# Mask additions on the tensor engine run two items ahead, with the scalar engine's relu order and the superblock hand-over rearranged to match

A Trainium2 kernel in raw Bass, reviewed for correctness before it was run.

## The reference

~~~python
import numpy as np
import jax
import jax.numpy as jnp
def _softmax(x, axis=-1):
    return jax.nn.softmax(x, axis=axis)
def _gelu(x):
    return jax.nn.gelu(x, approximate=True)
def _silu(x):
    return jax.nn.silu(x)
def _sigmoid(x):
    return jax.nn.sigmoid(x)
def _layernorm(x, axis=-1, eps=1e-5):
    m = jnp.mean(x, axis=axis, keepdims=True)
    v = jnp.var(x, axis=axis, keepdims=True)
    return (x - m) / jnp.sqrt(v + eps)
def _scatter_add(tgt, idx, src, axis=0):
    return tgt.at[idx].add(src)
def _segment_sum(src, seg, n):
    return jax.ops.segment_sum(src, seg, n)
kernel_name = 'mk_adj_resnorm_d1_adj_64_b69400'
def setup_inputs(seed: int = 0):
    np.random.seed(seed)
    _w = jnp.asarray
    def _rec_inputs():
        import jax
        import jax.numpy as jnp
        _gk = jax.random.key(seed)
        x = -9.806e-05 + 1 * jax.random.normal(jax.random.fold_in(_gk, 1), (8192, 64), jnp.float32)
        _a = jax.random.bernoulli(jax.random.fold_in(_gk, 2), 0.000488281, (8192, 8192))
        _a = jnp.logical_or(_a, jnp.swapaxes(_a, -1, -2))
        _a = jnp.logical_or(_a, jnp.eye(8192, dtype=bool))
        adj = _a.astype(jnp.int32)
        return x, adj
    x, adj = _rec_inputs()
    def _L0_gnn_setup():
        import jax, jax.numpy as jnp
        import numpy as np
        ALPHA = 0.2
        NEG_BIG = -9000000000000000.0
        key = jax.random.key(seed)
        k1, k2, k3, k4, k5 = jax.random.split(key, 5)
        N, M, F_in, F_out = (8192, 8192, 64, 64)
        item_embs = jax.random.normal(k1, (N, F_in), dtype=jnp.float32)
        entity_embs = jax.random.normal(k2, (M, F_in), dtype=jnp.float32)
        adj = jax.random.randint(k3, (N, M), 0, 2, dtype=jnp.int32)
        W = jax.random.normal(k4, (F_in, F_out), dtype=jnp.float32)
        a = jax.random.normal(k5, (2 * F_out, 1), dtype=jnp.float32)
        return {'item_embs': item_embs, 'entity_embs': entity_embs, 'adj': adj, 'W': W, 'a': a}
    _L0_gnn_all = _L0_gnn_setup()
    _L0_gnn_in = {k: v for k, v in _L0_gnn_all.items() if k in ('entity_embs', 'W', 'a', )}
    del _L0_gnn_all
    return {
        "x": x,
        "adj": adj,
        "L0_gnn_entity_embs": _L0_gnn_in["entity_embs"],
        "L0_gnn_W": _L0_gnn_in["W"],
        "L0_gnn_a": _L0_gnn_in["a"],
    }
def reference(x, adj, L0_gnn_entity_embs, L0_gnn_W, L0_gnn_a):
    import jax
    import jax.numpy as jnp
    def _L0_gnn_ref(item_embs, entity_embs, adj, W, a):
        import jax, jax.numpy as jnp
        import numpy as np
        ALPHA = 0.2
        NEG_BIG = -9000000000000000.0
        F_out = W.shape[1]
        Wh = item_embs @ W
        We = entity_embs @ W
        a1 = a[:F_out, 0]
        a2 = a[F_out:, 0]
        scores = (Wh @ a1)[:, None] + (We @ a2)[None, :]
        e = jnp.where(scores > 0, scores, ALPHA * scores)
        e = jnp.where(adj > 0, e, NEG_BIG)
        attention = jax.nn.softmax(e, axis=1)
        entity_emb_weighted = attention @ entity_embs
        h_prime = entity_emb_weighted + item_embs
        return jax.nn.elu(h_prime)
    x = _layernorm(x + _L0_gnn_ref(x, L0_gnn_entity_embs, adj, L0_gnn_W, L0_gnn_a), axis=-1)
    return x
_drawn_inputs = setup_inputs
def setup_inputs(seed=0):
    import zlib
    import numpy as np
    out = dict(_drawn_inputs(seed))
    spreads = {}
    factors = {}
    for name, (base, spread) in spreads.items():
        noise = np.random.default_rng([zlib.crc32(name.encode()), seed]).standard_normal(out[name].shape)
        drawn = base * np.exp(spread * noise) if base else spread * noise
        out[name] = jnp.asarray(drawn.astype(out[name].dtype))
    for name, factor in factors.items():
        out[name] = (out[name] * factor).astype(out[name].dtype)
    return out
~~~

## The kernel before

This version passed the check below.

~~~python
from contextlib import ExitStack
import concourse.bass as bass
from concourse import mybir
ALU = mybir.AluOpType
ACT = mybir.ActivationFunctionType
AX_X = mybir.AxisListType.X
F32 = mybir.dt.float32
BF16 = mybir.dt.bfloat16
I32 = mybir.dt.int32
P = 128
ROWS_PER_SB = 512
RB = ROWS_PER_SB // P
GROUP_COLS = 2048
GT = GROUP_COLS // P
SLOTS = 6
EDGE = 2.0 ** -64
FROM_EDGE = 2.0 ** 64
NO_MAX = -3.0e38
ALPHA = 0.2
EPS = 1e-5
LEAD = 5
X_BUFS = 3
CYCLE = 3
ORDER = "ADADAADADA"
ITEMS = []
for _kind in ORDER:
    _first = sum(2 if k == "A" else 1 for k, _, _ in ITEMS)
    ITEMS.append((_kind, _first, sum(1 for k, _, _ in ITEMS if k == _kind)))
NI = len(ITEMS)
NA = ORDER.count("A")
ND = ORDER.count("D")
assert 2 * NA + ND == GT and NA % 2 == 0 and ND == RB
D_AT = [i for i, (k, _, _) in enumerate(ITEMS) if k == "D"]
SPREAD_S_AT, CLEAR_AT = 1, 8
def item_before(kind, nth, back):
    count = NA if kind == "A" else ND
    wrapped = (nth - back) % count
    where = [i for i, (k, _, q) in enumerate(ITEMS) if k == kind and q == wrapped][0]
    return where + NI * ((nth - back) // count)
def build_gat_layer(nc, x, adj, ent, W, a, out):
    N, M = adj.shape
    F = W.shape[0]
    FA = F + 1
    JT = M // P
    G = M // GROUP_COLS
    SB = N // ROWS_PER_SB
    assert W.shape[1] == F and N == SB * ROWS_PER_SB and M == G * GROUP_COLS
    with ExitStack() as ctx:
        def sb_t(name, shape, dt=F32):
            return ctx.enter_context(nc.sbuf_tensor(name, shape, dt))
        def sem(name):
            return ctx.enter_context(nc.semaphore(name))
        adj_in = sb_t("adj_in", [P, RB, GROUP_COLS], I32)
        mask = sb_t("mask", [P, SLOTS, RB, GROUP_COLS], BF16)
        t_row = sb_t("t_row", [P, M], BF16)
        ent_aug = sb_t("ent_aug", [P, JT, FA])
        probs_a = sb_t("probs_a", [P, 2, 2 * ROWS_PER_SB])
        probs_d = sb_t("probs_d", [P, 2, ROWS_PER_SB])
        s_row = sb_t("s_row", [P, 2, ROWS_PER_SB])
        x_sb = sb_t("x_sb", [P, X_BUFS, RB, F])
        t_col = sb_t("t_col", [P, JT])
        t_hi = sb_t("t_hi", [P, JT])
        t_lo = sb_t("t_lo", [P, JT])
        t_below = sb_t("t_below", [P, JT])
        t_ends_part = sb_t("t_ends_part", [P, 2])
        t_ends_col = sb_t("t_ends_col", [2, 1])
        t_ends_diag = sb_t("t_ends_diag", [2, 2])
        t_ends = sb_t("t_ends", [P, 2])
        t_ref = sb_t("t_ref", [P, 1])
        t_least = sb_t("t_least", [P, 1])
        t_shift = sb_t("t_shift", [P, 1])
        ident = sb_t("ident", [P, P])
        ident_bf = sb_t("ident_bf", [P, P], BF16)
        ones = sb_t("ones", [P, P])
        zeros_bf = sb_t("zeros_bf", [P, ROWS_PER_SB], BF16)
        w_in = sb_t("w_in", [F, F])
        w_t = sb_t("w_t", [F, F])
        a_in = sb_t("a_in", [F, 2])
        a_rep = sb_t("a_rep", [F, 2, P])
        wa = sb_t("wa", [P, 2, F])
        ent_sum = sb_t("ent_sum", [P, FA])
        diag = sb_t("diag", [P, 2, ROWS_PER_SB])
        v_diag = sb_t("v_diag", [P, 2, ROWS_PER_SB], BF16)
        s_col = sb_t("s_col", [P, RB])
        t_max_part = sb_t("t_max_part", [P, RB, G])
        t_max = sb_t("t_max", [P, RB])
        top = sb_t("top", [P, RB])
        guard = sb_t("guard", [P, RB])
        v_col = sb_t("v_col", [P, RB])
        no_edge = sb_t("no_edge", [P, 3, RB])
        dot_junk = sb_t("dot_junk", [P, RB, F])
        sums = sb_t("sums", [P, RB, FA])
        inv_den = sb_t("inv_den", [P, RB])
        h = sb_t("h", [P, RB, F])
        h_neg = sb_t("h_neg", [P, RB, F])
        y = sb_t("y", [P, RB, F])
        stat = sb_t("stat", [P, 6, RB])
        rstd_guess = sb_t("rstd_guess", [P, RB])
        minus_half = sb_t("minus_half", [P, RB])
        res = sb_t("res", [P, 2, RB, F])
        z_a = ctx.enter_context(nc.psum_tensor("z_a", [P, 2, 2 * ROWS_PER_SB], F32))
        z_d = ctx.enter_context(nc.psum_tensor("z_d", [P, 2, ROWS_PER_SB], F32))
        acc = ctx.enter_context(nc.psum_tensor("acc", [P, 2, 512], F32))
        small_in = sem("small_in")
        ent_in = sem("ent_in")
        x_in = sem("x_in")
        adj_arrived = [sem(f"adj_arrived{r}") for r in range(RB)]
        pool_done = sem("pool_done")
        consts_made = sem("consts_made")
        setup_pe = sem("setup_pe")
        setup_dve = sem("setup_dve")
        setup_self = sem("setup_self")
        t_diag_made = sem("t_diag_made")
        t_spread = sem("t_spread")
        t_row_made = sem("t_row_made")
        ent_summed = sem("ent_summed")
        banks_marked = sem("banks_marked")
        mask_made = sem("mask_made")
        max_made = sem("max_made")
        guard_made = sem("guard_made")
        s_spread = sem("s_spread")
        s_kept = sem("s_kept")
        s_made = sem("s_made")
        s_diag_made = sem("s_diag_made")
        guard_step = sem("guard_step")
        sums_step = sem("sums_step")
        center_step = sem("center_step")
        normalize_step = sem("normalize_step")
        var_made = sem("var_made")
        rstd_guessed = sem("rstd_guessed")
        z_a_written = sem("z_a_written")
        z_d_written = sem("z_d_written")
        z_masked = sem("z_masked")
        probs_made = sem("probs_made")
        probs_used = sem("probs_used")
        acc_done = sem("acc_done")
        acc_taken = sem("acc_taken")
        h_made = sem("h_made")
        elu_made = sem("elu_made")
        res_made = sem("res_made")
        out_done = sem("out_done")
        res_stored = sem("res_stored")
        x_tiles = x.rearrange("(s r p) f -> s p r f", r=RB, p=P)
        out_tiles = out.rearrange("(s r p) f -> s p r f", r=RB, p=P)
        scratch = mask[:, SLOTS - 1].bitcast(F32)
        scratch = scratch.rearrange("p r c -> p (r c)")[:, 0:JT * F].rearrange("p (t f) -> p t f", f=F)
        T_SPREADS = JT // RB
        assert (CYCLE * G) % SLOTS == 0 and CYCLE % X_BUFS == 0 and (SB - 4) % CYCLE == 0
        block = ctx.enter_context(nc.Block())
        def pick(tensor, index):
            names = " ".join("abc"[:len(tensor.shape) - 2])
            return tensor[:, bass.ds(index, 1)].rearrange(f"p o {names} -> p (o {names[0]}) {names[1:]}"
                                                          if names else "p o -> p o")
        def wait_apart(engine, *waits):
            values = [(signal, engine.to_reg(value)) for signal, value in waits]
            engine.wait_ge(pool_done, 3)
            for signal, value in values:
                engine.wait_ge(signal, value)
        @block.sync
        def _(sp):
            sp.dma_start(w_in[:], W).then_inc(small_in, 16)
            for c in range(2):
                sp.dma_start(a_in[:, c:c + 1], a[c * F:(c + 1) * F, :]).then_inc(small_in, 16)
            sp.dma_start(ent_aug[:, :, 0:F], ent.rearrange("(t p) f -> p t f", p=P)).then_inc(ent_in, 16)
            def load_group(s, g, fresh=False):
                n = s * G + g
                for r in range(RB):
                    if not fresh:
                        sp.wait_ge(max_made, n * RB + (r + 1 - RB))
                    sp.dma_start(adj_in[:, r, :],
                                 adj[bass.ds((s * RB + r) * P, P), bass.ds(g * GROUP_COLS, GROUP_COLS)]
                                 ).then_inc(adj_arrived[r], 16)
            def load_x(s):
                sp.dma_start(pick(x_sb, s % X_BUFS), x_tiles[bass.ds(s, 1)].rearrange("o p r f -> p (o r) f")
                             ).then_inc(x_in, 16)
            load_group(0, 0, fresh=True)
            sp.dma_start(x_sb[:, 0], x_tiles[0]).then_inc(x_in, 16)
            with sp.Fori(1, G) as g:
                load_group(0, g)
            with sp.Fori(1, X_BUFS) as s:
                with sp.Fori(0, G) as g:
                    load_group(s, g)
                wait_apart(sp, (x_in, s * 16))
                load_x(s)
            with sp.Fori(X_BUFS, SB) as s:
                with sp.Fori(0, G) as g:
                    load_group(s, g)
                wait_apart(sp, (x_in, s * 16), (res_made, s - (X_BUFS - 1)))
                load_x(s)
        @block.gpsimd
        def _(pool):
            nc.gpsimd.memset(ident[:], 0.0).then_inc(pool_done, 1)
            nc.gpsimd.memset(minus_half[:], -0.5).then_inc(pool_done, 1)
            pool.wait_ge(pool_done, 2)
            nc.gpsimd.affine_select(out=ident[:], in_=ident[:], compare_op=ALU.not_equal, fill=1.0, base=0,
                                    pattern=[[-1, P]], channel_multiplier=1).then_inc(pool_done, 1)
            pool.sem_inc(res_stored, 1)
            with pool.Fori(0, SB) as s:
                pool.wait_ge(var_made, s + 1)
                nc.gpsimd.tensor_tensor(rstd_guess[:], stat[:, 2, :], minus_half[:], ALU.pow
                                        ).then_inc(rstd_guessed, 1)
                pool.wait_ge(res_made, s + 1)
                pool.dma_start(out_tiles[bass.ds(s, 1)].rearrange("o p r f -> p (o r) f"),
                               pick(res, s % 2)).then_inc(out_done, 16)
                pool.wait_ge(out_done, s * 16 + 16)
                pool.sem_inc(res_stored, 1)
        @block.scalar
        def _(act):
            for q in range(T_SPREADS):
                act.wait_ge(t_spread, q + 1)
                nc.scalar.activation(t_row[:, q * ROWS_PER_SB:(q + 1) * ROWS_PER_SB], z_a[:, q % 2, 0:ROWS_PER_SB],
                                     ACT.Copy).then_inc(t_row_made, 1)
            def leaky(s, g, k):
                _, first, nth = ITEMS[k]
                n = s * G + g
                wait_apart(act, (probs_made, n * NI + (NI + item_before("A", nth, 2) + 1)))
                for u in range(2):
                    ins = nc.scalar.activation(z_a[:, nth % 2, u * ROWS_PER_SB:(u + 1) * ROWS_PER_SB],
                                               pick(s_row, s % 2), ACT.Relu,
                                               bias=t_hi[:, bass.ds(g * GT + (first + u), 1)])
                ins.then_inc(z_a_written, 1)
            def exponential(s, g, k):
                kind, first, nth = ITEMS[k]
                n = s * G + g
                wait_apart(act, (z_masked, n * NI + (SLOTS * NI + k + 1)),
                           (probs_used, n * NI + (NI + item_before(kind, nth, 2) + 1)))
                z, probs = (z_a, probs_a) if kind == "A" else (z_d, probs_d)
                for u in range(2 if kind == "A" else 1):
                    cols = slice(u * ROWS_PER_SB, (u + 1) * ROWS_PER_SB)
                    ins = nc.scalar.activation(probs[:, nth % 2, cols], z[:, nth % 2, cols], ACT.Exp,
                                               bias=t_lo[:, bass.ds(g * GT + (first + u), 1)])
                ins.then_inc(probs_made, 1)
            def group(s, g, following=None):
                for k in range(1, NI):
                    if ITEMS[k][0] == "A":
                        leaky(s, g, k)
                    exponential(s, g, k - 1)
                if following is not None:
                    leaky(*following, 0)
                exponential(s, g, NI - 1)
            def elu(s):
                act.wait_ge(h_made, s + 1)
                nc.scalar.activation(h_neg[:], h_neg[:], ACT.Exp).then_inc(elu_made, 1)
            def superblock(s, first=False, last=False):
                group(s, 0, (s, 1))
                if not first:
                    elu(s - 1)
                with act.Fori(1, G - 1) as g:
                    group(s, g, (s, g + 1))
                if last:
                    group(s, G - 1)
                else:
                    for k in range(1, NI):
                        if ITEMS[k][0] == "A":
                            leaky(s, G - 1, k)
                        exponential(s, G - 1, k - 1)
                    act.wait_ge(s_kept, s + 2)
                    leaky(s + 1, 0, 0)
                    exponential(s, G - 1, NI - 1)
            act.sem_inc(probs_made, NI)
            act.wait_ge(banks_marked, 1)
            act.wait_ge(s_kept, 1)
            leaky(0, 0, 0)
            superblock(0, first=True)
            with act.Fori(1, SB - 1) as s:
                superblock(s)
            superblock(SB - 1, last=True)
            elu(SB - 1)
        @block.tensor
        def _(pe):
            pe.wait_ge(small_in, 48)
            pe.wait_ge(consts_made, 1)
            pe.transpose(acc[0:F, 0, 0:F], w_in[:], ident[0:F, 0:F]).then_inc(setup_pe, 1)
            pe.wait_ge(setup_dve, 1)
            for c in range(2):
                mm = pe.matmul(acc[:, 0, c * F:(c + 1) * F], a_rep[:, c, :], w_t[:], start=True, stop=True)
            mm.then_inc(setup_pe, 1)
            pe.wait_ge(setup_dve, 4)
            pe.transpose(acc[0:2, 1, 0:P], t_ends_part[:], ident[:]).then_inc(setup_pe, 1)
            pe.wait_ge(setup_dve, 6)
            pe.matmul(acc[:, 1, 0:2], ones[0:2, :], t_ends_diag[:], start=True, stop=True).then_inc(setup_pe, 1)
            for q in range(T_SPREADS):
                pe.wait_ge(t_diag_made, q + 1)
                if q >= 2:
                    pe.wait_ge(t_row_made, q - 1)
                pe.matmul(z_a[:, q % 2, 0:ROWS_PER_SB], ones[:], diag[:, q % 2, :], start=True, stop=True
                          ).then_inc(t_spread, 1)
            for t in range(JT):
                mm = pe.matmul(acc[:, 0, 0:FA], ones[:], ent_aug[:, t, :], start=(t == 0), stop=(t == JT - 1))
            mm.then_inc(ent_summed, 1)
            pe.wait_ge(t_row_made, T_SPREADS)
            for half in range(2):
                for b in range(2):
                    pe.matmul(z_a[:, half, b * ROWS_PER_SB:(b + 1) * ROWS_PER_SB], zeros_bf[:, 0:P], zeros_bf[:],
                              start=True, stop=True)
                mm = pe.matmul(z_d[:, half, :], zeros_bf[:, 0:P], zeros_bf[:], start=True, stop=True)
            mm.then_inc(banks_marked, 1)
            def add_mask(s, g, k, parity):
                kind, first, nth = ITEMS[k]
                n = s * G + g
                if kind == "A":
                    pe.wait_ge(z_a_written, n * NA + (nth + 1))
                    banks = [z_a[:, nth % 2, 0:ROWS_PER_SB], z_a[:, nth % 2, ROWS_PER_SB:2 * ROWS_PER_SB]]
                else:
                    pe.wait_ge(z_d_written, n * ND + (nth + 1))
                    banks = [z_d[:, nth % 2, :]]
                slot = pick(mask, n % SLOTS)
                for u, z in enumerate(banks):
                    for r in range(RB):
                        mm = pe.matmul(z[:, r * P:(r + 1) * P], slot[:, r, (first + u) * P:(first + u + 1) * P],
                                       v_diag[:, parity, r * P:(r + 1) * P],
                                       start=False, stop=True, skip_group_check=True)
                mm.then_inc(z_masked, 1)
            def weigh(s, g, k, parity):
                kind, first, nth = ITEMS[k]
                n = s * G + g
                pe.wait_ge(probs_made, n * NI + (NI + k + 1))
                for u in range(2 if kind == "A" else 1):
                    for r in range(RB):
                        c = (u * RB + r) * P
                        lhs = probs_a[:, nth % 2, c:c + P] if kind == "A" else probs_d[:, nth % 2, c:c + P]
                        mm = pe.matmul(acc[:, parity, r * FA:(r + 1) * FA], lhs, pick(ent_aug, g * GT + (first + u)),
                                       start=False, stop=True, skip_group_check=True)
                mm.then_inc(probs_used, 1)
            def spread_s(s, parity):
                pe.wait_ge(s_diag_made, s + 1)
                pe.matmul(acc[:, parity, :], ones[:], diag[:, 0, :], start=True, stop=True).then_inc(s_spread, 1)
            def clear_acc(s, parity):
                pe.wait_ge(s_kept, s + 1)
                pe.matmul(acc[:, parity, 0:RB * FA], zeros_bf[:, 0:P], zeros_bf[:, 0:RB * FA], start=True, stop=True)
            def superblock(s, parity, last=False):
                with pe.Fori(0, G - 1) as g:
                    for k in range(1, NI):
                        add_mask(s, g, k, parity)
                        weigh(s, g, k - 1, parity)
                    add_mask(s, g + 1, 0, parity)
                    weigh(s, g, NI - 1, parity)
                for k in range(1, NI):
                    add_mask(s, G - 1, k, parity)
                    weigh(s, G - 1, k - 1, parity)
                    if not last and k == SPREAD_S_AT:
                        spread_s(s + 1, 1 - parity)
                    if not last and k == CLEAR_AT:
                        clear_acc(s + 1, 1 - parity)
                if not last:
                    pe.wait_ge(guard_made, s + 2)
                    add_mask(s + 1, 0, 0, 1 - parity)
                weigh(s, G - 1, NI - 1, parity)
            pe.sem_inc(z_masked, SLOTS * NI)
            pe.sem_inc(probs_used, NI)
            spread_s(0, 0)
            clear_acc(0, 0)
            pe.wait_ge(guard_made, 1)
            add_mask(0, 0, 0, 0)
            superblock(0, 0)
            with pe.Fori(1, SB - 1, 2) as s:
                superblock(s, 1)
                superblock(s + 1, 0)
            superblock(SB - 1, 1, last=True)
        @block.vector
        def _(dve):
            nc.vector.memset(ones[:], 1.0).then_inc(setup_self, 1)
            nc.vector.memset(zeros_bf[:], 0.0).then_inc(setup_self, 1)
            nc.vector.memset(ent_aug[:, :, F:FA], 1.0).then_inc(setup_self, 1)
            dve.wait_ge(pool_done, 3)
            nc.vector.tensor_copy(ident_bf[:], ident[:]).then_inc(setup_self, 1)
            dve.wait_ge(setup_self, 4)
            dve.sem_inc(consts_made, 1)
            dve.wait_ge(small_in, 48)
            for c in range(2):
                nc.vector.tensor_scalar(a_rep[:, c, :], ones[0:F, :], a_in[:, c:c + 1], None, ALU.mult
                                        ).then_inc(setup_self, 1)
            dve.wait_ge(setup_pe, 1)
            dve.wait_ge(setup_self, 6)
            nc.vector.tensor_copy(w_t[:], acc[0:F, 0, 0:F]).then_inc(setup_dve, 1)
            dve.wait_ge(setup_pe, 2)
            nc.vector.tensor_copy(wa[:].rearrange("p c f -> p (c f)"), acc[:, 0, 0:2 * F]).then_inc(setup_dve, 1)
            dve.wait_ge(ent_in, 16)
            dve.wait_ge(setup_dve, 2)
            nc.vector.tensor_tensor(scratch, ent_aug[:, :, 0:F],
                                    wa[:, 1:2, :].broadcast_to([P, JT, F]), ALU.mult).then_inc(setup_dve, 1)
            dve.wait_ge(setup_dve, 3)
            nc.vector.tensor_reduce(t_col[:], scratch, AX_X, ALU.add).then_inc(setup_self, 1)
            dve.wait_ge(setup_self, 7)
            nc.vector.tensor_scalar(t_hi[:], t_col[:], 1.0 - ALPHA, None, ALU.mult)
            nc.vector.tensor_scalar(t_below[:], t_col[:], -1.0, None, ALU.mult).then_inc(setup_self, 1)
            nc.vector.tensor_reduce(t_ends_part[:, 0:1], t_col[:], AX_X, ALU.max)
            dve.wait_ge(setup_self, 8)
            nc.vector.tensor_reduce(t_ends_part[:, 1:2], t_below[:], AX_X, ALU.max).then_inc(setup_dve, 1)
            dve.wait_ge(setup_pe, 3)
            nc.vector.tensor_reduce(t_ends_col[:], acc[0:2, 1, 0:P], AX_X, ALU.max).then_inc(setup_dve, 1)
            dve.wait_ge(setup_dve, 5)
            nc.vector.tensor_scalar(t_ends_diag[:], ident[0:2, 0:2], t_ends_col[:], None, ALU.mult
                                    ).then_inc(setup_dve, 1)
            dve.wait_ge(setup_pe, 4)
            nc.vector.tensor_copy(t_ends[:], acc[:, 1, 0:2]).then_inc(setup_self, 1)
            dve.wait_ge(setup_self, 9)
            nc.vector.tensor_scalar(t_ref[:], t_ends[:, 0:1], 1.0, None, ALU.add)
            nc.vector.tensor_scalar(t_shift[:], t_ends[:, 1:2], ALPHA, 1.0, ALU.mult, ALU.add).then_inc(setup_self, 1)
            dve.wait_ge(setup_self, 10)
            nc.vector.tensor_scalar(t_below[:], t_col[:], t_ref[:], None, ALU.subtract).then_inc(setup_self, 1)
            nc.vector.tensor_scalar(t_lo[:], t_col[:], ALPHA, t_shift[:], ALU.mult, ALU.add)
            nc.vector.tensor_tensor(t_least[:], t_ends[:, 1:2], t_ref[:], ALU.add).then_inc(setup_self, 1)
            dve.wait_ge(setup_self, 12)
            nc.vector.tensor_scalar(t_least[:], t_least[:], -EDGE, None, ALU.mult).then_inc(setup_self, 1)
            for q in range(T_SPREADS):
                if q >= 2:
                    dve.wait_ge(t_spread, q - 1)
                for c in range(RB):
                    ins = nc.vector.tensor_scalar(diag[:, q % 2, c * P:(c + 1) * P], ident[:],
                                                  t_below[:, RB * q + c:RB * q + c + 1], None, ALU.mult)
                ins.then_inc(t_diag_made, 1)
            dve.wait_ge(ent_summed, 1)
            nc.vector.tensor_copy(ent_sum[:], acc[:, 0, 0:FA]).then_inc(setup_self, 1)
            dve.wait_ge(setup_self, 14)
            dve.wait_ge(t_row_made, T_SPREADS)
            def make_mask(s, phase, g, r):
                n = s * G + g
                dve.wait_ge(adj_arrived[r], n * 16 + 16)
                dve.wait_ge(z_masked, n * NI + NI)
                nc.vector.tensor_scalar(mask[:, (phase * G + g) % SLOTS, r, :], adj_in[:, r, :], 0.0, EDGE,
                                        ALU.is_le, ALU.max).then_inc(mask_made, 1)
            def find_max(s, phase, g, r):
                wait_apart(dve, (mask_made, (s * G + g) * RB + (r + 1)))
                spent = adj_in[:, r, :].bitcast(BF16)[:, 0:GROUP_COLS]
                nc.vector.tensor_tensor_reduce(spent, mask[:, (phase * G + g) % SLOTS, r, :],
                                               t_row[:, g * GROUP_COLS:(g + 1) * GROUP_COLS],
                                               1.0, NO_MAX, ALU.mult, ALU.max,
                                               t_max_part[:, r, g:g + 1]).then_inc(max_made, 1)
            def leaky(s, g, nth, fresh=False):
                first = ITEMS[D_AT[nth]][1]
                if not fresh:
                    dve.wait_ge(probs_made, (s * G + g) * NI + (NI + item_before("D", nth, 2) + 1))
                nc.vector.tensor_scalar(z_d[:, nth % 2, :], pick(s_row, s % 2),
                                        t_hi[:, bass.ds(g * GT + first, 1)], 0.0, ALU.add, ALU.max
                                        ).then_inc(z_d_written, 1)
            def chain(signal, rounds_done, steps):
                taken = []
                def then(ins):
                    taken.append(1)
                    assert len(taken) <= steps
                    ins.then_inc(signal, 1)
                    dve.wait_ge(signal, rounds_done * steps + len(taken))
                return then
            def make_s(s, phase):
                wait_apart(dve, (x_in, s * 16 + 16))
                xs = x_sb[:, phase % X_BUFS]
                for r in range(RB):
                    ins = nc.vector.tensor_tensor_reduce(dot_junk[:, r, :], xs[:, r, :], wa[:, 0, :], 1.0, 0.0,
                                                         ALU.mult, ALU.add, s_col[:, r:r + 1])
                ins.then_inc(s_made, 1)
                dve.wait_ge(s_made, s + 1)
                for r in range(RB):
                    ins = nc.vector.tensor_scalar(diag[:, 0, r * P:(r + 1) * P], ident[:], s_col[:, r:r + 1],
                                                  1.0 - ALPHA, ALU.mult, ALU.mult)
                ins.then_inc(s_diag_made, 1)
            def make_guard(s):
                then = chain(guard_step, s, 6)
                dve.wait_ge(max_made, s * (G * RB) + G * RB)
                then(nc.vector.tensor_reduce(t_max[:], t_max_part[:], AX_X, ALU.max))
                nc.vector.tensor_scalar(pick(no_edge, s % 3), t_max[:], -0.5, None, ALU.is_lt)
                then(nc.vector.tensor_scalar(top[:], t_max[:], t_least[:], FROM_EDGE, ALU.max, ALU.mult))
                then(nc.vector.scalar_tensor_tensor(out=top[:], in0=top[:], scalar=t_ref[:], in1=s_col[:],
                                                    op0=ALU.add, op1=ALU.add))
                then(nc.vector.scalar_tensor_tensor(out=guard[:], in0=top[:], scalar=ALPHA, in1=top[:],
                                                    op0=ALU.mult, op1=ALU.max))
                then(nc.vector.scalar_tensor_tensor(out=v_col[:], in0=s_col[:], scalar=ALPHA, in1=guard[:],
                                                    op0=ALU.mult, op1=ALU.subtract))
                then(nc.vector.tensor_scalar(v_col[:], v_col[:], t_shift[:], -1.0, ALU.subtract, ALU.min))
                for r in range(RB):
                    ins = nc.vector.tensor_scalar(pick(v_diag, s % 2)[:, r * P:(r + 1) * P],
                                                  ident_bf[:], v_col[:, r:r + 1], FROM_EDGE, ALU.mult, ALU.mult)
                ins.then_inc(guard_made, 1)
            def keep_s(s):
                dve.wait_ge(s_spread, s + 1)
                nc.vector.tensor_copy(pick(s_row, s % 2), pick(acc, s % 2)).then_inc(s_kept, 1)
                dve.wait_ge(s_kept, s + 1)
            def take_sums(s):
                then = chain(sums_step, s, 2)
                xs = pick(x_sb, s % X_BUFS)
                ne = pick(no_edge, s % 3)
                acc_rb = pick(acc, s % 2)[:, 0:RB * FA].rearrange("p (r f) -> p r f", r=RB)
                dve.wait_ge(probs_used, s * (G * NI) + (G * NI + NI))
                for r in range(RB):
                    ins = nc.vector.scalar_tensor_tensor(out=sums[:, r, :], in0=ent_sum[:], scalar=ne[:, r:r + 1],
                                                         in1=acc_rb[:, r, :], op0=ALU.mult, op1=ALU.add)
                ins.then_inc(acc_taken, 1)
                dve.wait_ge(acc_taken, s + 1)
                then(nc.vector.reciprocal(inv_den[:], sums[:, :, F]))
                for r in range(RB):
                    ins = nc.vector.scalar_tensor_tensor(out=h[:, r, :], in0=sums[:, r, 0:F], scalar=inv_den[:, r:r + 1],
                                                         in1=xs[:, r, :], op0=ALU.mult, op1=ALU.add)
                then(ins)
                nc.vector.tensor_scalar(h_neg[:], h[:], 0.0, None, ALU.min).then_inc(h_made, 1)
            def center(s):
                then = chain(center_step, s, 6)
                xs = pick(x_sb, s % X_BUFS)
                mean, ss = stat[:, 0, :], stat[:, 1, :]
                then(nc.vector.tensor_scalar(y[:], h[:], 0.0, -1.0, ALU.max, ALU.add))
                then(nc.vector.tensor_tensor(y[:], y[:], xs, ALU.add))
                dve.wait_ge(elu_made, s + 1)
                then(nc.vector.tensor_tensor(y[:], y[:], h_neg[:], ALU.add))
                then(nc.vector.tensor_reduce(ss, y[:], AX_X, ALU.add))
                then(nc.vector.tensor_scalar(mean, ss, 1.0 / F, None, ALU.mult))
                for r in range(RB):
                    ins = nc.vector.tensor_scalar(y[:, r, :], y[:, r, :], mean[:, r:r + 1], None, ALU.subtract)
                then(ins)
            def normalize(s):
                then = chain(normalize_step, s, 5)
                ss, var, half, g2, rstd = (stat[:, q, :] for q in range(1, 6))
                for r in range(RB):
                    ins = nc.vector.tensor_tensor_reduce(dot_junk[:, r, :], y[:, r, :], y[:, r, :], 1.0, 0.0,
                                                         ALU.mult, ALU.add, ss[:, r:r + 1])
                then(ins)
                nc.vector.tensor_scalar(var, ss, 1.0 / F, EPS, ALU.mult, ALU.add).then_inc(var_made, 1)
                dve.wait_ge(rstd_guessed, s + 1)
                then(nc.vector.tensor_tensor(g2, rstd_guess[:], rstd_guess[:], ALU.mult))
                then(nc.vector.tensor_tensor(half, g2, var, ALU.mult))
                then(nc.vector.tensor_scalar(half, half, -0.5, 1.5, ALU.mult, ALU.add))
                then(nc.vector.tensor_tensor(rstd, half, rstd_guess[:], ALU.mult))
                dve.wait_ge(res_stored, s + 1)
                for r in range(RB):
                    ins = nc.vector.tensor_scalar(pick(res, s % 2)[:, r, :], y[:, r, :], rstd[:, r:r + 1], None, ALU.mult)
                ins.then_inc(res_made, 1)
            def group(s, g, made, extra, last=False):
                for r in range(RB):
                    if made:
                        make_mask(*made, r)
                    if r < RB - 2:
                        leaky(s, g, r + 2)
                    elif g < G - 1:
                        leaky(s, g + 1, r - (RB - 2))
                    elif not last:
                        leaky(s + 1, 0, r - (RB - 2))
                    if made:
                        find_max(*made, r)
                    for stage in extra.get((g, r), []):
                        stage()
            def superblock(s, phase, first=False, ahead=2):
                following = (phase + 1) % CYCLE
                extra = {}
                def at(g, r, stage):
                    extra.setdefault((g, r), []).append(stage)
                if not first:
                    at(0, 1, lambda: take_sums(s - 1))
                    at(1, 1, lambda: center(s - 1))
                    at(1, 3, lambda: normalize(s - 1))
                if ahead:
                    at(2, 1, lambda: make_s(s + 1, following))
                    at(2, 3, lambda: make_guard(s + 1))
                    at(3, 1, lambda: keep_s(s + 1))
                for g in range(G):
                    if g < G - 1:
                        made = (s + 1, following, g + 1) if ahead else None
                    else:
                        made = (s + 2, (phase + 2) % CYCLE, 0) if ahead > 1 else None
                    if first and g == 0:
                        group(s, g, (s + 1, following, 0), extra)
                        for r in range(RB):
                            make_mask(*made, r)
                            find_max(*made, r)
                    else:
                        group(s, g, made, extra, last=not ahead)
            for g in range(G):
                for r in range(RB):
                    make_mask(0, 0, g, r)
                    find_max(0, 0, g, r)
            make_s(0, 0)
            make_guard(0)
            keep_s(0)
            for nth in range(2):
                leaky(0, 0, nth, fresh=True)
            superblock(0, 0, first=True)
            with dve.Fori(1, SB - 3, CYCLE) as s:
                for c in range(CYCLE):
                    superblock(s + c, (1 + c) % CYCLE)
            superblock(SB - 3, (SB - 3) % CYCLE)
            superblock(SB - 2, (SB - 2) % CYCLE, ahead=1)
            superblock(SB - 1, (SB - 1) % CYCLE, ahead=0)
            take_sums(SB - 1)
            center(SB - 1)
            normalize(SB - 1)
def kernel(**inputs):
    import numpy as _np
    import concourse.bacc as _bacc
    from concourse.bass_utils import run_bass_kernel_spmd as _run
    names = ["x", "adj", "L0_gnn_entity_embs", "L0_gnn_W", "L0_gnn_a"]
    nc = _bacc.Bacc("TRN2", target_bir_lowering=False, num_devices=1)
    arrays, args = {}, []
    for name in names:
        v = _np.ascontiguousarray(inputs[name])
        arrays[f"in_{name}"] = v
        args.append(nc.dram_tensor(f"in_{name}", v.shape, mybir.dt.from_np(v.dtype), kind="ExternalInput").ap())
    out = nc.dram_tensor("out", inputs["x"].shape, F32, kind="ExternalOutput").ap()
    build_gat_layer(nc, *args, out)
    return _run(nc, [arrays], core_ids=[0]).results[0]["out"]
~~~

## The change

The tensor engine should add masks two items ahead of the weighing matmuls instead of one, so that the scalar engine always finds a masked score bank ready for its exponential. To feed it, the scalar engine issues the relu of the next A item before the exponential of the current A item. The last group of a superblock now uses the same `group` routine, with the `s_kept` wait folded in. The `spread_s` and `clear_acc` positions are renumbered for the new loop index.

~~~diff
--- before.py
+++ after.py
@@ -29,10 +29,12 @@
 NI = len(ITEMS)
 NA = ORDER.count("A")
 ND = ORDER.count("D")
 assert 2 * NA + ND == GT and NA % 2 == 0 and ND == RB
+A_AT = [i for i, (k, _, _) in enumerate(ITEMS) if k == "A"]
 D_AT = [i for i, (k, _, _) in enumerate(ITEMS) if k == "D"]
-SPREAD_S_AT, CLEAR_AT = 1, 8
+SPREAD_S_AT, CLEAR_AT = 0, 7
+AHEAD = 2
 def item_before(kind, nth, back):
     count = NA if kind == "A" else ND
     wrapped = (nth - back) % count
     where = [i for i, (k, _, q) in enumerate(ITEMS) if k == kind and q == wrapped][0]
@@ -229,16 +231,19 @@
                     cols = slice(u * ROWS_PER_SB, (u + 1) * ROWS_PER_SB)
                     ins = nc.scalar.activation(probs[:, nth % 2, cols], z[:, nth % 2, cols], ACT.Exp,
                                                bias=t_lo[:, bass.ds(g * GT + (first + u), 1)])
                 ins.then_inc(probs_made, 1)
-            def group(s, g, following=None):
-                for k in range(1, NI):
+            def group(s, g, following=None, next_rows=False):
+                for k in range(NI):
                     if ITEMS[k][0] == "A":
-                        leaky(s, g, k)
-                    exponential(s, g, k - 1)
-                if following is not None:
-                    leaky(*following, 0)
-                exponential(s, g, NI - 1)
+                        nxt = [i for i in A_AT if i > k]
+                        if nxt:
+                            leaky(s, g, nxt[0])
+                        elif following is not None:
+                            if next_rows:
+                                act.wait_ge(s_kept, s + 2)
+                            leaky(*following, 0)
+                    exponential(s, g, k)
             def elu(s):
                 act.wait_ge(h_made, s + 1)
                 nc.scalar.activation(h_neg[:], h_neg[:], ACT.Exp).then_inc(elu_made, 1)
             def superblock(s, first=False, last=False):
@@ -249,15 +254,9 @@
                     group(s, g, (s, g + 1))
                 if last:
                     group(s, G - 1)
                 else:
-                    for k in range(1, NI):
-                        if ITEMS[k][0] == "A":
-                            leaky(s, G - 1, k)
-                        exponential(s, G - 1, k - 1)
-                    act.wait_ge(s_kept, s + 2)
-                    leaky(s + 1, 0, 0)
-                    exponential(s, G - 1, NI - 1)
+                    group(s, G - 1, (s + 1, 0), next_rows=True)
             act.sem_inc(probs_made, NI)
             act.wait_ge(banks_marked, 1)
             act.wait_ge(s_kept, 1)
             leaky(0, 0, 0)
@@ -329,30 +328,33 @@
                 pe.wait_ge(s_kept, s + 1)
                 pe.matmul(acc[:, parity, 0:RB * FA], zeros_bf[:, 0:P], zeros_bf[:, 0:RB * FA], start=True, stop=True)
             def superblock(s, parity, last=False):
                 with pe.Fori(0, G - 1) as g:
-                    for k in range(1, NI):
-                        add_mask(s, g, k, parity)
-                        weigh(s, g, k - 1, parity)
-                    add_mask(s, g + 1, 0, parity)
-                    weigh(s, g, NI - 1, parity)
-                for k in range(1, NI):
-                    add_mask(s, G - 1, k, parity)
-                    weigh(s, G - 1, k - 1, parity)
+                    for k in range(NI):
+                        if k + AHEAD < NI:
+                            add_mask(s, g, k + AHEAD, parity)
+                        else:
+                            add_mask(s, g + 1, k + AHEAD - NI, parity)
+                        weigh(s, g, k, parity)
+                for k in range(NI):
+                    if k + AHEAD < NI:
+                        add_mask(s, G - 1, k + AHEAD, parity)
+                    elif not last:
+                        if k + AHEAD == NI:
+                            pe.wait_ge(guard_made, s + 2)
+                        add_mask(s + 1, 0, k + AHEAD - NI, 1 - parity)
+                    weigh(s, G - 1, k, parity)
                     if not last and k == SPREAD_S_AT:
                         spread_s(s + 1, 1 - parity)
                     if not last and k == CLEAR_AT:
                         clear_acc(s + 1, 1 - parity)
-                if not last:
-                    pe.wait_ge(guard_made, s + 2)
-                    add_mask(s + 1, 0, 0, 1 - parity)
-                weigh(s, G - 1, NI - 1, parity)
             pe.sem_inc(z_masked, SLOTS * NI)
             pe.sem_inc(probs_used, NI)
             spread_s(0, 0)
             clear_acc(0, 0)
             pe.wait_ge(guard_made, 1)
-            add_mask(0, 0, 0, 0)
+            for k in range(AHEAD):
+                add_mask(0, 0, k, 0)
             superblock(0, 0)
             with pe.Fori(1, SB - 1, 2) as s:
                 superblock(s, 1)
                 superblock(s + 1, 0)
~~~

## The check

The check is the build for the chip, then a run in the instruction-level simulator with its race detector on. The run must end, and the outputs must be finite and agree with the reference within bounds. The ways it can end:

A. it passes
B. a data race: two accesses to the same memory (SBUF, PSUM or DRAM) that nothing orders, a PSUM bank conflict among them
C. a semaphore race: a wait that different increments can meet, or an increment or clear that is not ordered with a wait and can change what the wait sees
D. deadlock or hang: instructions wait on each other for ever, whether the build finds the cycle, the simulator stops, or the run times out
E. NaN or inf turns up in an output or on the way
F. wrong values: finite, but they differ from the reference by more than the check allows
G. a read of memory that was never written or still holds another tile's data, or an access out of bounds
H. the build refuses the kernel: no space, an operand or instruction that the hardware rules do not allow, or a check of the builder such as low-precision accumulation
I. the chip stops the program with an error

## The review, before the run

Items are A at 0, 2, 4, 5, 7, 9 and D at 1, 3, 6, 8, with `NI`=10, `G`=4, `SB`=16. M(j) is `add_mask`, W(j) is `weigh`, E(j) is `exponential` and L(j) is `leaky`, with j running on across groups.

**Deadlock, the largest risk.**
- The tensor queue is now M(k+2), W(k), so M(j) comes before W(j-2).
- The scalar order in a group is L2 E0 E1 L4 E2 E3 L5 E4 L7 E5 E6 L9 E7 E8 L10 E9.
- L(j) waits on E of the A item two back, a distance of 3 or 4. In each case that E is already ahead in scalar program order: L5 on E2, L7 on E4, L10 on E7, L12 on E9.
- One of the tightest cases is L5, which follows E3, while M(5) stands right after W(2). E3 needs M(3), which is three masks earlier, and a D weigh five items back. No cycle results.
- E(i) needs W(i-3) at the nearest, which needs E(i-3) and stands after M(i-1) in the tensor queue. Every chain goes to a lower index.
- D items: the vector engine's L(j) waits on E(j-5), and M(j) stands after W(j-3).

**Group and superblock edge.**
- M(s+1,0,1) is new here and needs `z_d_written` to reach (s+1)*16+1. The vector engine gives it at group 3, r=2, through `leaky(s + 1, 0, r - (RB - 2))`. That is after `keep_s(s+1)` at (3,1), and it waits only on E6 of group 3.
- `keep_s` needs `spread_s`, which is still directly after W(0) of group 3. `clear_acc` is still directly after W(7). The renumbered constants keep both places relative to `weigh`.
- M(s+1,0,0) needs L(s+1,0,0), which needs `s_kept` at s+2 from (3,1). Nothing at (3,1) waits for W8 or W9 of that group.
- `take_sums(s)` needs W(s,3,9), which now follows M(s+1,0,1). That mask's D relu is issued at (s,3,2), before `take_sums` at (s+1,0,1).

**Counts.**
- Prologue M(0), M(1), then ten per group; the last group with `last` adds only items 2 to 9. The total is 640, so `z_masked` ends at 60+640.
- M order equals item order, so the `z_masked`, `z_a_written` and `z_d_written` thresholds keep their meaning.
- First trip: L2 waits for `probs_made` of 10, which the initial `sem_inc` meets. E0 waits for `z_masked` of 61 and `probs_used` of 8, and 10 are preset.

**Races.**
- Mask slots: `make_mask` waits for `n * NI + NI`, which with the 60 preset means all masks of group n-6 are added. Reading earlier only helps.
- Masks and `v_diag` of s+1: `pe.wait_ge(guard_made, s + 2)` at k=8 stands before both early additions. `make_guard` follows all `find_max` calls of s+1, and both calls pass `1 - parity`.
- `v_diag` reuse: the write for s+1 at (s,2,3) comes after `z_masked` waits that cover all of s-1.
- `z_a`: two halves of two banks each. L(j) waits for the exponential that last read its half, and M(j) waits for L(j). `z_d` works the same way with one bank per parity. No two engines meet in a bank.
- `probs_a` and `probs_d`: the `probs_used` waits are unchanged.
- `acc`: `spread_s` waits for `s_diag_made`, which follows `take_sums(s-1)`. `clear_acc` waits for `s_kept`. Weighing of s uses the other bank.
- `s_row`: the scalar engine takes the `s_kept` wait only at k=9, the one place where `nxt` is empty, and before its first read of the new rows.

**Semaphore ownership.** Each semaphore touched is raised by one engine in program order. Signals and thresholds are unchanged.

**PSUM bits and numerics.** The `banks_marked` matmuls still set the bits of every score bank, and later additions use `start=False`. The Trainium skill's PSUM page says engine writes leave the bits alone, so the masks still accumulate onto the relu output. Each item's operations and the accumulation order into `acc` are unchanged.

**Build.** Slices stay in bounds: `g + 1` is at most 3. The one added expression shape, item 1 with `g + 1` or `s + 1`, uses forms already present. Register pressure on the tensor engine is hardly changed.

The place that deserves the least trust is the k=8 and k=9 hand-over in the tensor engine's last group, where a second mask addition now depends on the vector engine's next-superblock relu. Traced above, it closes.

A 0.89, B 0.03, C 0.01, D 0.03, E 0.005, F 0.015, G 0.005, H 0.01, I 0.005

Forecast: A

## The result

The version passed the check.

## An earlier try

An earlier version of this change deadlocked:

~~~text
DeadlockException: Deadlock detected!
simulate(): machine quiescent with 42 timeline(s) still parked — deadlock:
  core 0 I-2762: parked on DeviceAcquire { device: Engine { engine: PE, component: WAIT_STAGE }, role: OTHER, parts: DeviceParts { mask: 65535, mode: 0 } }
  core 0 I-2762: parked on SemWait { wait: SyncWait { sync_type: semaphore, id: 130, ant_name: Some("z_a_written"), wait_mode: sem_ge_imm, wait_value: Some(20), wait_reg: None }, receive_overhead_ns: 29 }
  core 0 I-2763: parked on DeviceAcquire { device: Engine { engine: PE, component: WAIT_STAGE }, role: OTHER, parts: DeviceParts { mask: 65535, mode: 0 } }
  core 0 I-2764: parked on DeviceAcquire { device: Engine { engine: PE, component: WAIT_STAGE }, role: OTHER, parts: DeviceParts { mask: 65535, mode: 0 } }
  core 0 I-2765: parked on DeviceAcquire { device: Engine { engine: PE, component: WAIT_STAGE }, role: OTHER, parts: DeviceParts { mask: 65535, mode: 0 } }
  core 0 I-2766: parked on DeviceAcquire { device: Engine { engine: PE, component: WAIT_STAGE }, role: OTHER, parts: DeviceParts { mask: 65535, mode: 0 } }
[cut]
~~~

From that version to this one:

~~~diff
--- before.py
+++ after.py
@@ -232,13 +232,15 @@
                     ins = nc.scalar.activation(probs[:, nth % 2, cols], z[:, nth % 2, cols], ACT.Exp,
                                                bias=t_lo[:, bass.ds(g * GT + (first + u), 1)])
                 ins.then_inc(probs_made, 1)
-            def group(s, g, following=None):
+            def group(s, g, following=None, next_rows=False):
                 for k in range(NI):
                     if ITEMS[k][0] == "A":
                         nxt = [i for i in A_AT if i > k]
                         if nxt:
                             leaky(s, g, nxt[0])
                         elif following is not None:
+                            if next_rows:
+                                act.wait_ge(s_kept, s + 2)
                             leaky(*following, 0)
                     exponential(s, g, k)
             def elu(s):
@@ -253,8 +255,7 @@
                 if last:
                     group(s, G - 1)
                 else:
-                    act.wait_ge(s_kept, s + 2)
-                    group(s, G - 1, (s + 1, 0))
+                    group(s, G - 1, (s + 1, 0), next_rows=True)
             act.sem_inc(probs_made, NI)
             act.wait_ge(banks_marked, 1)
             act.wait_ge(s_kept, 1)
~~~

## Which parts matter

Each of these was run through the same check:

- the change without its part at lines 253 to 259 (from `for k in range(1, NI):`) of the kernel before: passed the check
- the change without its part at lines 333 to 340 (from `for k in range(1, NI):`) of the kernel before: failed with a data race ("PsumBankConflict: PSUM bank conflict (core 0): Activation READ(z_d) and the earlier PE WRITE(z_d) both use PSUM bank 4, partitions 0-31, and nothing orders them: the earlier instruction is PE instruction #109 and engine Activation is only synchronized with PE instructions through #105. Two engines may not access one 2048-byte PSUM bank within the same 32-partition quadrant at the same time, reads included and whether or not their bytes overlap (here partitions 0-127 on PE and 0-127 on Activation): the bank is one single-ported RAM per partition and the h")

## Why

Items are A at 0, 2, 4, 5, 7, 9 and D at 1, 3, 6, 8. Write M, W, E and L for `add_mask`, `weigh`, `exponential` and `leaky`.

**The `s_kept` wait, decided by the earlier try.** The earlier try had `act.wait_ge(s_kept, s + 2)` before the whole last group. Its code order for superblock 0, group 3 was:
- Scalar engine: the wait for `s_kept` 2, then L2, E0, E1 and the rest.
- Tensor engine: M2, W0, then `spread_s(1)`.
- Vector engine: `leaky(0, 3, 2)` at r=0, `leaky(0, 3, 3)` at r=1, then `keep_s(1)`.

The scalar engine waits for `keep_s(1)`. That waits for `spread_s(1)`, which stands behind M2. M2 waits for `n * NA + (nth + 1)` = 3·6+2 = 20 on `z_a_written`, and the relu that gives 20 stands behind the scalar engine's wait. The tool shows this tensor-engine wait: `z_a_written`, value 20.

By code count the vector engine is caught too. `leaky(0, 3, 2)` needs `probs_made` 42, while the preset and three groups give 40. The printed part of the tool text does not show this second loop.

In this version `if next_rows:` puts the wait at k=9, just before `leaky(*following, 0)`. L2 to L9 and E0 to E8 are then ahead of it. `spread_s(s + 1, 1 - parity)` follows W0, and no wait on the vector engine before `keep_s` needs an exponential of group 3 past E3, so nothing before `keep_s` needs what stands behind the wait.

**The look-ahead counts.** Bank order rests on `z_masked` counting each item's mask exactly once. The prologue `for k in range(AHEAD):` issues M0 and M1, and the body starts at `k + AHEAD`, so M2 comes next.

The run without the new loop lines kept that prologue but restored a body that starts at M1. M1 was therefore added twice. Counting transposes and matmuls from 1:
- setup 91, `spread_s` 92, `clear_acc` 93;
- M0 to 101, M1 to 105, the repeated M1 106 to 109.

E1 waits for `z_masked` 62, which the first M1 meets at #105. The tool names the write at #109 into `z_d` and synchronization "only" through #105. Nothing then orders the repeated M1 and E1, which use one PSUM bank. This run shows that prologue and body must agree. It is not a test of one-item against two-item look-ahead.

**Superblock hand-over.** M(s+1,0,0) and M(s+1,0,1) now both come before W9. `pe.wait_ge(guard_made, s + 2)` at k=8 covers both. The relu for the second is issued by the vector engine at (3,2), after `keep_s(s + 1)`, waits on `probs_made` for E6 of group 3, and stands before `take_sums(s)`, which needs W9. Issuing that relu after `take_sums(s)` would make a cycle (not run).

**What is not settled.** The run with the old inline last group on the scalar engine passed, so correctness there does not depend on issuing the relu earlier. Old relu order in the other groups, the old `SPREAD_S_AT` and `CLEAR_AT` values, and a missing `guard_made` wait were each not run alone. Nothing shown measures speed.

## On a chip

No run on a chip is shown. The Trainium skill's page "PSUM — Partial Sum Buffer" says that two engines in one bank and quadrant at the same time raise an error and can lose data, so a chip run leans on the same `z_a_written`, `z_d_written`, `z_masked` and `probs_made` waits under real timing. Whether two-item look-ahead saves time there is open.

## The review in hindsight

The forecast was right. The deciding step was the group and superblock edge: "Nothing at (3,1) waits for W8 or W9 of that group", with `spread_s` "still directly after W(0)" and the `s_kept` wait placed "only at k=9". The last of these is what the earlier try broke by waiting before L2; `spread_s` stood directly after W0 there too. The `z_d_written` value and the E6 dependency of the early D mask were also worked out and agree with the code.

There are two small flaws. "M(3), which is three masks earlier" than M(5) is wrong: it is two earlier, and the conclusion stands. The deadlock check of the `s_kept` wait names W8 and W9, but not what the way to `keep_s` does need. What keeps it free of deadlock is that the waits on that way need no exponential of group 3 past E3, while the scalar wait comes after E8. The review left that to be inferred.

The run without the new loop lines shows why the review's count "Prologue M(0), M(1), then ten per group" matters: there M1 was issued twice, and E1, released by the first, was not ordered with the second.

## What to carry to other kernels

When a wait is hoisted or folded into a shared routine, list every instruction it now holds back on that engine, and check that whoever must meet the wait needs none of them. Here the same wait deadlocked at the head of the group and passed just before the first use of the new rows.

When a software pipeline's look-ahead changes, the prologue, the body's first index and the last trip must change together. One item issued twice shifts a counting semaphore, and the consumer can start while its bank is still being written.
